# A change to a kernel

A Trainium2 kernel in raw Bass. Each change is traced through the code before it is run; then its result is given, and at the end why.

## The inputs

From the reference program:

~~~python
kernel_name = 'mk_adj_resnorm_d2_adj_r2_bb3e44'
~~~

The reference program's inputs, by name, type and shape:

~~~text
x: float32 [64, 128, 128]
adj: int32 [64, 128, 128]
nodemask: float32 [64, 128]
L0_gnn_a_0: float32 [128, 1]
L0_gnn_a_1: float32 [128, 1]
L0_gnn_a_2: float32 [128, 1]
L0_gnn_a_3: float32 [128, 1]
L1_gnn_W_fwd: float32 [128, 128]
L1_gnn_W_bwd: float32 [128, 128]
L1_gnn_W_loop: float32 [128, 128]
L1_gnn_Wg_fwd: float32 [128, 128]
L1_gnn_Wg_bwd: float32 [128, 128]
L1_gnn_Wg_loop: float32 [128, 128]
L1_gnn_b_fwd: float32 [39, 128]
L1_gnn_b_bwd: float32 [39, 128]
L1_gnn_b_loop: float32 [1, 128]
L1_gnn_bg_fwd: float32 [39, 128]
L1_gnn_bg_bwd: float32 [39, 128]
L1_gnn_bg_loop: float32 [1, 128]
~~~

## The kernel

This version passes the check below. Parts that the changes do not touch are left out, as marked.

~~~python
from contextlib import ExitStack
import concourse.bass as bass
from concourse import mybir
ALU = mybir.AluOpType
ACT = mybir.ActivationFunctionType
F32 = mybir.dt.float32
BF16 = mybir.dt.bfloat16
I32 = mybir.dt.int32
AX_X = mybir.AxisListType.X
AX_XY = mybir.AxisListType.XY
P = 128
G = 4
RING = 4 * G
SLOPE = 0.2
EPS = 1e-5
PENALTY = 2.0 ** 120
NEG_INF = -9000000000000000.0
KINDS = 4
RELATIONS = 40
LOOP, FWD, BWD = range(3)
FLOAT_MAX = 3.0e38
AHEAD = 5
XATS = 4
SIZES = [4] * 16
START = [sum(SIZES[:g]) for g in range(len(SIZES) + 1)]
HALVES = [(0, 1) if n == G else (g % 2,) for g, n in enumerate(SIZES)]
ABSENT_BLOCKS = [4] * 4 + [8] * 6
MASK_BLOCKS = [8] * 8
NORMS_LAG = 4
MERGED = [g for g in range(NORMS_LAG, len(SIZES)) if SIZES[g] == G and SIZES[g - NORMS_LAG] == G]
SPLIT = (len(SIZES) - 2, len(SIZES) - 1)
WEIGHED_BY = "vvppppppssssssss"
RELU_BY = "vvvvssssssssssss"
TURNED_BY = "vvvsssssssssssss"
Y_BY = ["vvsp"] * 11 + ["vsss"] * 5
OUT_BY = ["pppp"] * 10 + ["vvss"] * 3 + ["ssss"] + ["vsvs", "vsvv"]
ORDER = {
    "tensor": """
        products:0 products:1 turn_probs:0 products:2 turn_probs:1 attend:0 products:3 turn_probs:2 products:4
        attend:1 mix_weights:0 products:5 turn_probs:3 turn_y:0 attend:2 turn_probs:4 gates:0 attend:3 sums:0 turn_y:1
        products:6 turn_probs:5 attend:4 gates:1 turn_y:2 products:7 turn_probs:6 attend:5 sums:1 turn_y:3 products:8
        gates:2 attend:6 products:9 sums:2 turn_probs:7 turn_y:4 gates:3 products:10 attend:7 sums:3 turn_probs:8
        turn_y:5 gates:4 products:11 turn_probs:9 attend:8 sums:4 gates:5 turn_y:6 attend:9 products:12 turn_probs:10
        sums:5 gates:6 products:13 turn_probs:11 turn_y:7 sums:6 attend:10 turn_y:8 gates:7 turn_probs:12 attend:11
        sums:7 products:14 attend:12 gates:8 turn_y:9 turn_probs:13 products:15 sums:8 gates:9 attend:13 turn_y:10
        turn_probs:14 sums:9 turn_y:11 gates:10 attend:14 turn_probs:15 sums:10 turn_y:12 gates:11 attend:15 sums:11
        gates:12 turn_y:13 sums:12 gates:13 turn_y:14 sums:13 gates_h0:14 gates_h1:14 turn_y:15 sums_h0:14 gates_h0:15
        sums_h1:14 gates_h1:15 sums_h0:15 sums_h1:15
# ... lines 49 to 55 left out
        tanhs:4 relu_s:11 weigh_s:12 turned_y:5 turned_probs_s:9 y_s:7 exp:10 tanhs:5 weigh_s:13 turned_y:6 exp:11
        relu_s:12 mask:6 turned_probs_s:10 exp:12 tanhs:6 weigh_s:14 relu_s:13 turned_y:7 turned_probs_s:11 y_s:8
        mask:8 y_s:9 turned_y:8 tanhs:7 absent:14 exp:13 turned_probs_s:12 y_s:10 relu_s:14 weigh_s:15 exp:14 tanhs:8
        turned_y:9 turned_probs_s:13 y_s:11 relu_s:15 tanhs:9 mask:10 turned_y:10 turned_probs_s:14 exp:15 y_s:12
        tanhs:10 turned_y:11 mask:12 turned_probs_s:15 y_s:13 tanhs:11 turned_y:12 mask:14 tanhs:12 turned_y:13
        finish_s:10 y_s:14 tanhs:13 turned_y:14 finish_s:11 y_s:15 tanhs_h0:14 tanhs_h1:14 turned_y:15 finish_s:12
        tanhs_h0:15 tanhs_h1:15 finish_s:13 finish_s_h0:14 finish_s_h1:14 finish_s_h0:15
        """,
    "vector": """
        weigh_v:0 weigh_v:1 relu_v:0 scores:0 relu_v:1 scores:1 turned_probs_v:0 relu_v:2 turned_probs_v:1 scores:2
        residual1:0 relu_v:3 turned_probs_v:2 scores:3 stats1:0 scores:4 residual1:1 y_v:0 stats1:1 scores:5
        residual1:2 stats1:2 values:0 y_v:1 residual1:3 residual2:0 stats1:3 y_v:2 scores:6 residual1:4 y_v:3 stats1:4
        stats2:0 values:1 scores:7 residual1:5 residual2:1 stats1:5 scores:8 stats2:1 values:2 y_v:4 residual1:6
        residual2:2 scores:9 stats1:6 stats2:2 y_v:5 values:3 scores:10 residual1:7 stats1:7 residual2:3 stats2:3
        y_v:6 values:4 scores:11 residual1:8 residual2:4 stats1:8 stats2:4 values:5 y_v:7 residual1:9 scores:12
        residual2:5 stats1:9 stats2:5 values:6 y_v:8 scores:13 residual2:6 stats2:6 residual1:10 stats1:10 values:7
        y_v:9 residual1:11 residual2:7 stats1:11 scores:14 stats2:7 y_v:10 values:8 residual1:12 y_v:11 stats1:12
        residual2:8 stats2:8 scores:15 values:9 residual1:13 residual2:9 stats1:13 stats2:9 y_v:12 values:10
        residual1:14 stats1:14 residual2:10 y_v:13 stats2:10 values:11 residual1:15 stats1:15 residual2:11 values:12
# ... lines 75 to 96 left out
def program(nc, x, x_t, adj, adj_rows, a_0, a_all, w, wg_t, b_loop, b_fwd, b_bwd, out):
    n_groups = len(SIZES)
# ... lines 99 to 101 left out
    with ExitStack() as ctx:
        def sb(name, shape, dt=F32):
            return ctx.enter_context(nc.sbuf_tensor(name, shape, dt))
        def ps(name, shape, dt=F32):
            return ctx.enter_context(nc.psum_tensor(name, shape, dt))
        def sem(name):
            return ctx.enter_context(nc.semaphore(name))
        warm = sb("warm", [P, P])
        ident = sb("ident", [P, P])
        penalties = sb("penalties", [P, P], BF16)
# ... lines 112 to 127 left out
        xt_all = inputs[:, xt_at:adj_at].rearrange("p (g d) -> p g d", d=P)
        adj_all = inputs[:, adj_at:adj_at + n_graphs * P].bitcast(I32).rearrange("p (g d) -> p g d", d=P)
        def graphs(g):
            return slice(START[g], START[g + 1])
        def ring(at, n):
            return slice(at % RING, at % RING + n)
        mask = sb("mask", [P, RING, P])
        absent = sb("absent", [P, RING, P], BF16)
# ... lines 136 to 139 left out
        xat = sb("xat", [P, XATS, G, P])
        rel4 = sb("rel4", [P, 2, G, P])
        nscore = sb("nscore", [P, 2, G, P])
        nmax = sb("nmax", [P, 2, G])
# ... lines 144 to 163 left out
        late_shift = sb("late_shift", [P, 2, G])
        out_s = sb("out_s", [P, 2, G, P])
        p_e = ps("p_e", [P, G, P])
        p_ut = ps("p_ut", [P, G, P])
        p_o = ps("p_o", [P, 2, 2, 2 * P])
        p_yt = ps("p_yt", [P, G, P])
        p_hg = ps("p_hg", [P, G, 2, P])
        p_ag = ps("p_ag", [P, G, P])
        first_e = (p_e[:], p_ag[:], p_yt[:], p_hg[:, 2:4].rearrange("p a b d -> p (a b) d"))
        table_loaded = sem("table_loaded")
        warm_ready = sem("warm_ready")
        warmed = sem("warmed")
        w_loaded = sem("w_loaded")
        others_loaded = sem("others_loaded")
        a_loaded = sem("a_loaded")
        b_loaded = sem("b_loaded")
        x_loaded = [sem(f"x_loaded{g}") for g in range(n_groups)]
        xt_loaded = [sem(f"xt_loaded{g}") for g in range(n_groups)]
        adj_loaded = [sem(f"adj_loaded{g}") for g in range(n_groups)]
# ... lines 183 to 187 left out
        w_ready = sem("w_ready")
        sum_done = sem("sum_done")
        general_known = sem("general_known")
        mask_done = sem("mask_done")
        absent_done = sem("absent_done")
        xat_by_v = sem("xat_by_v")
        xat_by_s = sem("xat_by_s")
        xat_by_p = sem("xat_by_p")
        e_done = sem("e_done")
        rel4_by_v = sem("rel4_by_v")
        rel4_by_s = sem("rel4_by_s")
        score_done = sem("score_done")
        exp_done = sem("exp_done")
        tu_done = sem("tu_done")
        ut_by_v = sem("ut_by_v")
        ut_by_s = sem("ut_by_s")
        av_done = sem("av_done")
        rz_done = sem("rz_done")
        r1_done = sem("r1_done")
# ... lines 207 to 270 left out
        first_rel = [1, 2, 2]
# ... lines 272 to 308 left out
        def each_term(eng, b, f, start=None):
            before = 0
            for direction in (LOOP, FWD, BWD):
                if start is not None:
                    start(b, direction)
                with eng.Fori(0, n_rel[direction]) as j:
                    f(b * terms + before + j, direction, j)
                before += n_rel[direction]
# ... lines 317 to 333 left out
        def general_pool(pool):
            pool.wait_ge(general_known, 1)
            found = pool.value_load(general[0:1, 0:1], min_val=0, max_val=1)
            with pool.If(found > 0):
                with pool.Fori(0, 2 * n_graphs) as n:
                    wait_alone(nc.gpsimd, g_mv_ready, n + 1)
                    nc.gpsimd.tensor_scalar(g_var[:], g_mv[:, 1:2], EPS, None, ALU.add).then_inc(g_var_ready, 1)
                    pool.wait_ge(g_var_ready, n + 1)
                    nc.gpsimd.tensor_tensor(g_rstd[:], g_var[:], minus_half[:, 0:1], ALU.pow)\
                        .then_inc(g_rstd_ready, 1)
            pool.nop()
# ... lines 345 to 352 left out
                    def tanh_of_gate(n, direction, j):
                        act.wait_ge(g_gate_in, 3 * (n + 1))
                        nc.scalar.activation(g_tanh[:], g_g[:], ACT.Tanh, scale=0.5).then_inc(g_tanh_ready, 1)
                    each_term(act, b, tanh_of_gate)
            act.nop()
        def general_vector(dve):
            dve.wait_ge(general_known, 1)
            found = dve.value_load(general[0:1, 0:1], min_val=0, max_val=1)
            with dve.If(found > 0):
# ... lines 362 to 367 left out
                with dve.Fori(0, n_graphs) as b:
                    def stats(n):
                        dve.wait_ge(g_res_ready, n)
                        nc.vector.bn_stats(g_stats[:], g_res[:]).then_inc(g_stats_ready, 1)
                        wait_alone(nc.vector, g_stats_ready, n)
                        nc.vector.bn_aggr(g_mv[:], g_stats[:]).then_inc(g_mv_ready, 1)
                        dve.wait_ge(g_rstd_ready, n)
# ... lines 375 to 414 left out
                    def set_relation(b, direction):
                        nc.vector.memset(g_rel[:], float(first_rel[direction])).then_inc(g_rel_set, 1)
                    def term(n, direction, j):
# ... lines 418 to 425 left out
                        dve.wait_ge(g_gate_in, 3 * (n + 1))
                        nc.vector.tensor_scalar(g_rel[:], g_rel[:], 1.0, None, ALU.add).then_inc(g_rel_set, 1)
                        dve.wait_ge(g_tanh_ready, n + 1)
                        nc.vector.scalar_tensor_tensor(out=g_vals[:], in0=g_tanh[:], scalar=1.0, in1=g_h[:],
                                                       op0=ALU.add, op1=ALU.mult).then_inc(g_vals_ready, 1)
                        dve.wait_ge(g_term_made, n + 1)
                        nc.vector.tensor_tensor(g_acc[:], p_ag[:, 0], g_acc[:], ALU.add).then_inc(g_term_added, 1)
                        dve.wait_ge(g_rel_set, n + b * 3 + direction + 2)
                        dve.wait_ge(g_term_added, n + 1)
                    each_term(dve, b, term, set_relation)
                    dve.wait_ge(g_term_added, terms * (b + 1))
                    nc.vector.scalar_tensor_tensor(out=g_res[:], in0=g_acc[:], scalar=0.0, in1=g_y[:],
                                                   op0=ALU.max, op1=ALU.add).then_inc(g_res_ready, 1)
                    stats(2 * b + 2)
                    nc.vector.tensor_scalar(g_out[:], g_res[:], g_mv[:, 0:1], g_rstd[:], ALU.subtract, ALU.mult)\
                        .then_inc(g_out_ready, 1)
            dve.nop()
        def general_tensor(pe):
            pe.wait_ge(general_known, 1)
            found = pe.value_load(general[0:1, 0:1], min_val=0, max_val=1)
            with pe.If(found > 0):
                pe.wait_ge(st2_done, n_graphs // 2)
                pe.wait_ge(others_loaded, 16 * 2)
                for k in range(3):
                    nc.tensor.transpose(p_hg[:, k, 0], w_rows[:, k], ident[:]).then_inc(g_w_made, 1)
                    nc.tensor.matmul(p_hg[:, k, 1], w_rows[:, k], wg_s[:, k], start=True, stop=True)\
                        .then_inc(g_w_made, 1)
                pe.wait_ge(g_w_ready, 3)
                with pe.Fori(0, n_graphs) as b:
                    pe.wait_ge(g_loaded, 32 * (b + 1))
                    nc.tensor.transpose(p_o[:, 1, 0, 0:P], g_x[:], ident[:]).then_inc(g_turned, 1)
                    pe.wait_ge(g_adjf_ready, b + 1)
                    nc.tensor.transpose(p_o[:, 1, 1, 0:P], g_adjf[:, 0], ident[:]).then_inc(g_turned, 1)
                    pe.wait_ge(g_xa_ready, KINDS * (b + 1))
                    for k in range(KINDS):
                        last = nc.tensor.matmul(p_e[:, k], g_xa[:, k], g_xt[:], start=True, stop=True)
                    last.then_inc(g_e_made, 1)
                    pe.wait_ge(g_prob_ready, b + 1)
                    nc.tensor.transpose(p_ut[:, 0], g_prob[:], ident[:]).then_inc(g_prob_turned, 1)
                    pe.wait_ge(g_prob_t_ready, b + 1)
                    nc.tensor.matmul(p_o[:, 0, 0, 0:P], g_prob_t[:], g_x[:], start=True, stop=True).then_inc(g_attended, 1)
                    pe.wait_ge(g_y_ready, b + 1)
                    nc.tensor.transpose(p_yt[:, 0], g_y[:], ident[:]).then_inc(g_y_turned, 1)
                    pe.wait_ge(g_y_t_ready, b + 1)
                    for k in range(3):
                        last = nc.tensor.matmul(p_hg[:, k], g_y_t[:], g_w[:, k], start=True, stop=True)
                    last.then_inc(g_hg_made, 1)
                    def sum_of_relation(n, direction, j):
                        pe.wait_ge(g_vals_ready, n + 1)
                        nc.tensor.matmul(p_ag[:, 0], g_sel[:], g_vals[:], start=True, stop=True)\
                            .then_inc(g_term_made, 1)
# ... lines 477 to 479 left out
        def wait_alone(eng, semaphore, value):
            eng.wait_ge(semaphore, value)
            eng.sem_inc(wait_over[eng], 1)
        def half(h):
            return slice(h * G // 2, (h + 1) * G // 2)
        def part(g, h):
            return half(h) if SIZES[g] == G else slice(0, SIZES[g])
        def made(h, g):
            return sum(h in of for of in HALVES[:max(0, g + 1)])
        def same_place(g, h):
            return (h,) if SIZES[g] == G and SIZES[g - 2] == G else HALVES[g - 2]
        def blocks_of(sizes):
            return [START.index(sum(sizes[:b])) for b in range(len(sizes))]
        def block_at(sizes, g):
            b = blocks_of(sizes).index(g)
            return b, START[g], sizes[b]
        def blocks_for(sizes, g):
            return next(b for b in range(1, len(sizes) + 1) if sum(sizes[:b]) >= START[g + 1])
        def groups_under(at):
            return sum(start < at for start in START[:-1])
        def run(eng, stages):
            steps = [(name, int(g)) for name, g in (s.split(":") for s in ORDER[eng].split())]
            for stage in stages:
                assert [g for name, g in steps if name == stage] == list(groups_of(stage))
            for name, g in steps:
                stages[name](g)
        def groups_of(stage):
            by = stage[-1]
            if stage[:-3] == "finish_s":
                return [g for g in SPLIT if "s" in OUT_BY[g][half(int(stage[-1]))]]
            if stage[-3:] in ("_h0", "_h1"):
                return SPLIT
            if stage in ("gates", "tanhs", "values", "sums", "residual2", "stats2", "store"):
                return [g for g in range(n_groups) if g not in SPLIT]
            if stage == "absent":
                return blocks_of(ABSENT_BLOCKS)
            if stage == "norms":
                return MERGED
            if stage == "norm1":
                return [g for g in range(n_groups) if g not in MERGED]
            if stage == "norm2":
                return [g for g in range(n_groups) if g + NORMS_LAG not in MERGED and g not in SPLIT]
            if stage == "mask":
                return blocks_of(MASK_BLOCKS)
            if stage in ("load_weights", "load_others", "prepare_w", "mix_weights", "evac_weights"):
                return [0]
            if stage.startswith("relu_"):
                return [g for g in range(n_groups) if RELU_BY[g] == by]
            if stage.startswith("turned_probs_"):
                return [g for g in range(n_groups) if TURNED_BY[g] == by]
            if stage.startswith("weigh_"):
                return [g for g in range(n_groups) if WEIGHED_BY[g] == by]
            if stage.startswith("y_"):
                return [g for g in range(n_groups) if by in Y_BY[g]]
            if stage.startswith("finish_"):
                return [g for g in range(n_groups) if by in OUT_BY[g] and g not in SPLIT]
            return range(n_groups)
        def e_bank(g):
            return (first_e[g] if g < len(first_e) else p_e[:])[:, 0:SIZES[g]]
        def o_place(g, i):
            return p_o[:, i // 2 if SIZES[g] == G else g % 2, i % 2]
        def sums_bank(g, h):
            if g in SPLIT:
                return ((p_ag[:, 0:2], p_o[:, 0, :, 0:P]), (p_ut[:, 0:2], p_e[:, 0:2]))[SPLIT.index(g)][h]
            return p_ag[:, part(g, h)]
        def late(g):
            return SPLIT.index(g)
        def late_res(g):
            return xat[:, late(g)]
        def late_out(g):
            return xat[:, 2 + late(g)]
        def summed(g, h=1):
            return g + sum(of < g for of in SPLIT) + (h if g in SPLIT else 0) + 1
        def weighed(by, g):
            return WEIGHED_BY[:max(0, g + 1)].count(by)
        def ut_made(eng, g):
            if "v" in TURNED_BY[:g + 1]:
                eng.wait_ge(ut_by_v, TURNED_BY[:g + 1].count("v"))
            if "s" in TURNED_BY[:g + 1]:
                eng.wait_ge(ut_by_s, TURNED_BY[:g + 1].count("s"))
        def y_made(by, g, i=G - 1):
            return sum(of.count(by) for of in Y_BY[:max(0, g)]) + Y_BY[g][:i + 1].count(by)
        def moved1(g):
            return sum("s" in of or "p" in of for of in Y_BY[:g + 1])
        def shifted1(g):
            return sum("s" in of for of in Y_BY[:g + 1])
        def out_made(by, g):
            return sum(of.count(by) for of in OUT_BY[:max(0, g + 1)])
        def out_groups(by, g):
            return sum(by in of for of in OUT_BY[:max(0, g + 1)])
        def alone2(g):
            return sum(of + NORMS_LAG not in MERGED for of in range(g + 1))
        def normed_half(g, h):
            return alone2(g - 1) + h + 1 + (g == SPLIT[1])
        def shifted2_alone(g):
            return sum("s" in OUT_BY[of] and of + NORMS_LAG not in MERGED for of in range(g + 1))
        def wait_rstd2(eng, g):
            if g + NORMS_LAG in MERGED:
                eng.wait_ge(rstd1_done, g + NORMS_LAG + 1)
            else:
                eng.wait_ge(rstd2_done, alone2(g))
        def graphs_by(by, table, g):
            return [i for i in range(SIZES[g]) if table[g][i] in by]
        def all_y(eng, g):
            if "v" in Y_BY[g]:
                eng.wait_ge(y_by_v, y_made("v", g))
            if "s" in Y_BY[g]:
                eng.wait_ge(y_by_s, y_made("s", g))
            if "p" in Y_BY[g]:
                eng.wait_ge(y_by_p, y_made("p", g))
        def all_out(eng, g):
            if "p" in OUT_BY[g]:
                eng.wait_ge(out_by_p, out_groups("p", g))
            if "v" in OUT_BY[g]:
                eng.wait_ge(out_by_v, out_made("v", g))
            if "s" in OUT_BY[g]:
                eng.wait_ge(out_by_s, out_made("s", g))
        @block.sync
        def _(sp):
            def load_scores(g):
                if g >= AHEAD + 1:
                    sp.wait_ge(e_done, g - AHEAD)
                sp.dma_start(xt_all[:, graphs(g)], x_t[:, graphs(g)]).then_inc(xt_loaded[g], 16)
                sp.dma_start(adj_all[:, graphs(g)], adj_rows[:, graphs(g)]).then_inc(adj_loaded[g], 16)
            def load_values(g):
                sp.dma_start(x_all[:, graphs(g), 0:P], x_v[:, graphs(g)]).then_inc(x_loaded[g], 16)
            def load_weights(g):
                sp.dma_start(w_rows[:, LOOP], w[LOOP]).then_inc(w_loaded, 16)
                sp.dma_start(wg_s[:, LOOP], wg_t[LOOP]).then_inc(w_loaded, 16)
                sp.dma_start(b_rows[:], b_loop).then_inc(b_loaded, 16)
            def load_others(g):
                sp.dma_start(w_rows[:, FWD:], w[FWD:].rearrange("k f d -> f k d")).then_inc(others_loaded, 16)
                sp.dma_start(wg_s[:, FWD:], wg_t[FWD:].rearrange("k f e -> f k e")).then_inc(others_loaded, 16)
            def store_half(g, h):
                for by, made_by in (("v", out_by_v), ("s", out_by_s)):
                    if by in OUT_BY[g][half(h)]:
                        sp.wait_ge(made_by, out_made(by, g - 1) + OUT_BY[g][0:2 * h + 2].count(by))
                sp.dma_start(out_v[:, graphs(g)][:, half(h)], late_out(g)[:, half(h)]).then_inc(stored[g % 2], 16)
            def store(g):
                k, n = g % 2, SIZES[g]
                all_out(sp, g)
                sp.dma_start(out_v[:, graphs(g)], out_s[:, k, 0:n]).then_inc(stored[k], 16)
# ... lines 622 to 640 left out
            def weigh(g):
                pool.wait_ge(a_loaded, 16)
                pool.wait_ge(xt_loaded[g], 16)
                if g >= XATS:
                    pool.wait_ge(e_done, g - XATS + 1)
                n = SIZES[g]
                nc.gpsimd.tensor_tensor(xat[:, g % XATS, 0:n].rearrange("p g d -> p (g d)"),
                                        xt_all[:, graphs(g)].rearrange("p g d -> p (g d)"),
                                        a_col[:].broadcast_to([P, n * P]), ALU.mult).then_inc(xat_by_p, 1)
# ... lines 650 to 685 left out
            def y_p(g):
                k = g % 2
                pool.wait_ge(minus1_done, moved1(g))
                pool.wait_ge(rstd1_done, g + 1)
                if g >= 4:
                    pool.wait_ge(r2_done, g - 3)
                    pool.wait_ge(ty_done, g - 3)
                for i in graphs_by("p", Y_BY, g):
                    nc.gpsimd.tensor_scalar(y[:, g % 4, i], res1[:, k, i], minus1[:, k, i:i + 1],
                                            rs1[:, k, 1, i:i + 1], ALU.add, ALU.mult).then_inc(y_by_p, 1)
# ... lines 696 to 750 left out
            def norm2_half(g, h):
                k = late(g)
                pool.wait_ge(st2_done, START[g] // 2 + h + 1)
                nc.gpsimd.tensor_scalar(late_rs[:, k, 0, half(h)], late_st[:, k, half(h), 2], 1.0 / P, EPS, ALU.mult, ALU.add)\
                    .then_inc(var2_done, 1)
                pool.wait_ge(var2_done, normed_half(g, h))
                nc.gpsimd.tensor_tensor(late_rs[:, k, 1, half(h)], late_rs[:, k, 0, half(h)], minus_half[:, half(h)],
                                        ALU.pow).then_inc(rstd2_done, 1)
# ... lines 759 to 763 left out
        def _(act):
            def absents(g):
                b, at, n = block_at(ABSENT_BLOCKS, g)
                for of in range(g, groups_under(at + n)):
                    act.wait_ge(adj_loaded[of], 16)
                if at >= RING:
                    act.wait_ge(e_done, groups_under(at + n - RING))
                if b == 0:
                    act.wait_ge(const_done, 7)
                nc.scalar.activation(absent[:, ring(at, n)], adj_all[:, at:at + n], ACT.Relu, scale=-1.0, bias=1.0,
                                     accum_out=sums[:, 0, b:b + 1]).then_inc(absent_done, 1)
            def masks(g):
                b, at, n = block_at(MASK_BLOCKS, g)
                for of in range(g, groups_under(at + n)):
                    act.wait_ge(adj_loaded[of], 16)
                if at >= RING:
                    for h in range(2):
                        act.wait_ge(ag_done[h], made(h, groups_under(at + n - RING) - 1))
                nc.scalar.activation(mask[:, ring(at, n)], adj_all[:, at:at + n], ACT.Relu,
                                     accum_out=sums[:, 1, b:b + 1]).then_inc(mask_done, 1)
            def weigh(g):
                act.wait_ge(a_loaded, 16)
                act.wait_ge(xt_loaded[g], 16)
                if g >= XATS:
                    act.wait_ge(e_done, g - XATS + 1)
                nc.scalar.activation(xat[:, g % XATS, 0:SIZES[g]], xt_all[:, graphs(g)], ACT.Copy, scale=a_col[:])\
                    .then_inc(xat_by_s, 1)
            def rel(g):
                k = g % 2
                act.wait_ge(e_done, g + 1)
                if g >= 2:
                    act.wait_ge(score_done, START[g - 1])
                nc.scalar.activation(rel4[:, k, 0:SIZES[g]], e_bank(g), ACT.Relu, scale=1.0 / SLOPE - 1.0).then_inc(rel4_by_s, 1)
            def exps(g):
                k = g % 2
                if g >= 2:
                    act.wait_ge(tu_done, g - 1)
                for i in range(SIZES[g]):
                    act.wait_ge(score_done, START[g] + i + 1)
                    nc.scalar.activation(prob[:, k, i], nscore[:, k, i], ACT.Exp, scale=-1.0,
                                         bias=nmax[:, k, i:i + 1]).then_inc(exp_done, 1)
            def evac_ut(g):
                act.wait_ge(tu_done, g + 1)
                if g >= 2:
                    act.wait_ge(av_done, g - 1)
                nc.scalar.activation(prob_t[:, g % 2, 0:SIZES[g]], p_ut[:, 0:SIZES[g]], ACT.Copy).then_inc(ut_by_s, 1)
            def y_s(g):
                k = g % 2
                act.wait_ge(shift1_done, shifted1(g))
                act.wait_ge(r1_done, START[g + 1])
                if g >= 4:
                    act.wait_ge(r2_done, g - 3)
                    act.wait_ge(ty_done, g - 3)
                for i in graphs_by("s", Y_BY, g):
                    nc.scalar.activation(y[:, g % 4, i], res1[:, k, i], ACT.Identity, scale=rs1[:, k, 1, i:i + 1],
                                         bias=shift1[:, k, i:i + 1]).then_inc(y_by_s, 1)
            def finish_s(g):
                k = g % 2
                if g + NORMS_LAG in MERGED:
                    act.wait_ge(shift1_done, shifted1(g + NORMS_LAG))
                else:
                    act.wait_ge(shift2_done, shifted2_alone(g))
                act.wait_ge(r2_done, summed(g))
                if g >= 2:
                    act.wait_ge(stored[k], 16 * (g // 2))
                for i in graphs_by("s", OUT_BY, g):
                    nc.scalar.activation(out_s[:, k, i], res2[:, k, i], ACT.Identity, scale=rs2[:, k, 1, i:i + 1],
                                         bias=shift2[:, k, i:i + 1]).then_inc(out_by_s, 1)
            def finish_s_half(g, h):
                k, shifts = late(g), out_made("s", g) - out_made("s", SPLIT[0] - 1)
                if h == 0 and "s" in OUT_BY[g][half(1)]:
                    shifts -= 1
                act.wait_ge(late_shift_done, shifts)
                act.wait_ge(rstd2_done, normed_half(g, h))
                act.wait_ge(r2_done, summed(g, h))
                for i in range(2 * h, 2 * h + 2):
                    if OUT_BY[g][i] == "s":
                        nc.scalar.activation(late_out(g)[:, i], late_res(g)[:, i], ACT.Identity, scale=late_rs[:, k, 1, i:i + 1],
                                             bias=late_shift[:, k, i:i + 1]).then_inc(out_by_s, 1)
            def evac_weights(g):
                act.wait_ge(w_pe, 1)
                nc.scalar.activation(w_both[:, 0:P], p_hg[:, 0, 0], ACT.Copy, scale=0.5).then_inc(w_ready, 1)
                nc.scalar.activation(w_both[:, P:2 * P], p_hg[:, 0, 1], ACT.Copy).then_inc(w_ready, 1)
            def evac_yt(g):
                act.wait_ge(ty_done, g + 1)
                if g >= 2:
                    h = HALVES[g - 2][-1]
                    act.wait_ge(hg_done[h], made(h, g - 2))
                nc.scalar.activation(y_t[:, g % 2, 0:SIZES[g]], p_yt[:, 0:SIZES[g]], ACT.Copy, bias=1.0).then_inc(yt_done, 1)
            def tanhs(g, hs=None):
                k = g % 2
                for h in hs or HALVES[g]:
                    act.wait_ge(hg_done[h], made(h, g))
                    if g >= 2:
                        for of in same_place(g, h):
                            act.wait_ge(vals_done[of], made(of, g - 2))
                    nc.scalar.activation(th[:, k, part(g, h)], p_hg[:, half(h), 1], ACT.Tanh, scale=0.5)\
                        .then_inc(tanh_done[h], 1)
# ... lines 862 to 872 left out
        def _(dve):
            nc.vector.memset(warm[:], 0.0).then_inc(warm_ready, 1)
            def weigh(g):
                dve.wait_ge(a_loaded, 16)
                dve.wait_ge(xt_loaded[g], 16)
                if g >= XATS:
                    dve.wait_ge(e_done, g - XATS + 1)
                nc.vector.tensor_scalar(xat[:, g % XATS, 0:SIZES[g]].rearrange("p g d -> p (g d)"),
                                        xt_all[:, graphs(g)].rearrange("p g d -> p (g d)"), a_col[:], None, ALU.mult)\
                    .then_inc(xat_by_v, 1)
            def rel(g):
                dve.wait_ge(e_done, g + 1)
                if g >= 2:
                    dve.wait_ge(score_done, START[g - 1])
                nc.vector.tensor_scalar(rel4[:, g % 2, 0:SIZES[g]], e_bank(g), 0.0, 1.0 / SLOPE - 1.0, ALU.max, ALU.mult)\
                    .then_inc(rel4_by_v, 1)
            def evac_ut(g):
                dve.wait_ge(tu_done, g + 1)
                if g >= 2:
                    dve.wait_ge(av_done, g - 1)
                nc.vector.tensor_copy(prob_t[:, g % 2, 0:SIZES[g]], p_ut[:, 0:SIZES[g]]).then_inc(ut_by_v, 1)
            def scores(g):
                k = g % 2
                if RELU_BY[g] == "s":
                    dve.wait_ge(rel4_by_s, RELU_BY[:g + 1].count("s"))
                else:
                    dve.wait_ge(rel4_by_v, RELU_BY[:g + 1].count("v"))
                if g >= 2:
                    dve.wait_ge(exp_done, START[g - 1])
                for i in range(SIZES[g]):
                    nc.vector.tensor_tensor_reduce(nscore[:, k, i], e_bank(g)[:, i], rel4[:, k, i], -SLOPE, FLOAT_MAX,
                                                   ALU.add, ALU.min, nmax[:, k, i:i + 1]).then_inc(score_done, 1)
            def residual1(g):
                k, n = g % 2, SIZES[g]
                dve.wait_ge(av_done, g + 1)
# ... lines 908 to 915 left out
                for i in range(n):
                    nc.vector.scalar_tensor_tensor(out=res1[:, k, i], in0=o_place(g, i)[:, 0:P],
                                                   scalar=rz[:, k, i:i + 1], in1=x_all[:, START[g] + i, 0:P],
                                                   op0=ALU.mult, op1=ALU.add).then_inc(r1_done, 1)
            def stats1(g):
                k = g % 2
                for i in range(0, SIZES[g], 2):
                    dve.wait_ge(r1_done, START[g] + i + 2)
                    nc.vector.bn_stats(st1[:, k, i:i + 2].rearrange("p a c -> p (a c)"),
                                       res1[:, k, i:i + 2].rearrange("p a d -> p d a")).then_inc(st1_done, 1)
            def y_v(g):
                k = g % 2
                dve.wait_ge(rstd1_done, g + 1)
                dve.wait_ge(st1_done, START[g + 1] // 2)
                if g >= 4:
                    dve.wait_ge(r2_done, g - 3)
                    dve.wait_ge(ty_done, g - 3)
                for i in graphs_by("v", Y_BY, g):
                    nc.vector.scalar_tensor_tensor(out=y[:, g % 4, i], in0=res1[:, k, i], scalar=st1[:, k, i, 1:2],
                                                   in1=rs1[:, k, 1, i:i + 1].broadcast_to([P, P]),
                                                   op0=ALU.subtract, op1=ALU.mult).then_inc(y_by_v, 1)
            def values(g, hs=None):
                k = g % 2
                for h in hs or HALVES[g]:
                    dve.wait_ge(tanh_done[h], made(h, g))
                    if g >= 2:
                        for of in same_place(g, h):
                            dve.wait_ge(ag_done[of], made(of, g - 2))
                    nc.vector.scalar_tensor_tensor(out=vals[:, k, part(g, h)], in0=th[:, k, part(g, h)], scalar=1.0,
                                                   in1=p_hg[:, half(h), 0], op0=ALU.add, op1=ALU.mult)\
                        .then_inc(vals_done[h], 1)
            def residual2(g):
                k, n = g % 2, SIZES[g]
                if g >= 2:
                    all_out(dve, g - 2)
                all_y(dve, g)
                for h in HALVES[g]:
                    dve.wait_ge(ag_done[h], made(h, g))
                nc.vector.scalar_tensor_tensor(out=res2[:, k, 0:n], in0=p_ag[:, 0:n], scalar=0.0, in1=y[:, g % 4, 0:n],
                                               op0=ALU.max, op1=ALU.add).then_inc(r2_done, 1)
            def residual2_half(g, h):
                k = late(g)
                dve.wait_ge(e_done, n_groups)
                all_y(dve, g)
                dve.wait_ge(ag_done[h], made(h, g))
                nc.vector.scalar_tensor_tensor(out=late_res(g)[:, half(h)], in0=sums_bank(g, h), scalar=0.0,
                                               in1=y[:, g % 4, half(h)], op0=ALU.max, op1=ALU.add).then_inc(r2_done, 1)
            def finish_half(g, h):
                k = late(g)
# ... lines 965 to 971 left out
                for i in range(2 * h, 2 * h + 2):
                    if OUT_BY[g][i] == "v":
                        nc.vector.scalar_tensor_tensor(out=late_out(g)[:, i], in0=late_res(g)[:, i],
                                                       scalar=late_st[:, k, i, 1:2],
                                                       in1=late_rs[:, k, 1, i:i + 1].broadcast_to([P, P]),
                                                       op0=ALU.subtract, op1=ALU.mult).then_inc(out_by_v, 1)
            def finish_v(g):
                k = g % 2
                wait_rstd2(dve, g)
                dve.wait_ge(st2_done, START[g + 1] // 2)
                if g >= 2:
                    dve.wait_ge(stored[k], 16 * (g // 2))
                for i in graphs_by("v", OUT_BY, g):
                    nc.vector.scalar_tensor_tensor(out=out_s[:, k, i], in0=res2[:, k, i], scalar=st2[:, k, i, 1:2],
                                                   in1=rs2[:, k, 1, i:i + 1].broadcast_to([P, P]),
                                                   op0=ALU.subtract, op1=ALU.mult).then_inc(out_by_v, 1)
            def stats2(g):
                k = g % 2
                for i in range(0, SIZES[g], 2):
                    dve.wait_ge(r2_done, summed(g, i // 2))
                    nc.vector.bn_stats(st2[:, k, i:i + 2].rearrange("p a c -> p (a c)"),
                                       res2[:, k, i:i + 2].rearrange("p a d -> p d a")).then_inc(st2_done, 1)
            def stats2_half(g, h):
                dve.wait_ge(r2_done, summed(g, h))
                nc.vector.bn_stats(late_st[:, late(g), half(h)].rearrange("p a c -> p (a c)"),
                                   late_res(g)[:, half(h)].rearrange("p a d -> p d a")).then_inc(st2_done, 1)
            run("vector", {"weigh_v": weigh, "relu_v": rel, "turned_probs_v": evac_ut, "scores": scores, "residual1": residual1,
                           "stats1": stats1, "y_v": y_v, "values": values, "residual2": residual2,
                           "stats2": stats2, "finish_v": finish_v,
                           "values_h0": lambda g: values(g, (0,)), "values_h1": lambda g: values(g, (1,)),
                           "residual2_h0": lambda g: residual2_half(g, 0),
                           "residual2_h1": lambda g: residual2_half(g, 1),
                           "stats2_h0": lambda g: stats2_half(g, 0), "stats2_h1": lambda g: stats2_half(g, 1),
                           "finish_v_h0": lambda g: finish_half(g, 0), "finish_v_h1": lambda g: finish_half(g, 1)})
            dve.wait_ge(mask_done, len(MASK_BLOCKS))
            dve.wait_ge(absent_done, len(ABSENT_BLOCKS))
            dve.wait_ge(const_done, 7)
            nc.vector.tensor_reduce(sum_rows[:], sums[:], AX_XY, ALU.add).then_inc(sum_done, 1)
            dve.wait_ge(sum_done, 2)
            nc.vector.tensor_scalar(general[:], p_e[0:1, 0, 0:1], float(x.shape[0] * P * P), None,
# ... lines 1012 to 1014 left out
        def _(pe):
            pe.wait_ge(warm_ready, 1)
            for i in range(9):
                nc.tensor.matmul(p_ag[:, 0], warm[:], warm[:], start=True, stop=True).then_inc(warmed, 1)
            pe.wait_ge(ident_done, 2)
            def products(g):
                k, n = g % XATS, SIZES[g]
                if g == len(first_e):
                    pe.wait_ge(score_done, START[1])
                elif g > len(first_e):
                    pe.wait_ge(score_done, START[g])
                if WEIGHED_BY[g] == "v":
                    pe.wait_ge(xat_by_v, weighed("v", g))
                elif WEIGHED_BY[g] == "s":
                    pe.wait_ge(xat_by_s, weighed("s", g))
                else:
                    pe.wait_ge(xat_by_p, weighed("p", g))
                for i in range(n):
                    nc.tensor.matmul(e_bank(g)[:, i], xat[:, k, i], xt_all[:, START[g] + i], start=(i == 0), stop=False,
                                     skip_group_check=True)
                pe.wait_ge(absent_done, blocks_for(ABSENT_BLOCKS, g))
                nc.tensor.matmul(e_bank(g), penalties[:], absent[:, ring(START[g], n)], start=False, stop=True,
                                 skip_group_check=True).then_inc(e_done, 1)
            def mix_weights(g):
                pe.wait_ge(w_step, 9)
                pe.wait_ge(b_loaded, 16)
                nc.tensor.matmul(p_hg[:, 0], mean_row[:], b_rows[:], start=True, stop=False, skip_group_check=True)
                nc.tensor.matmul(p_hg[:, 0, 0], w_mid[:], ident[:], start=False, stop=False, skip_group_check=True)
                nc.tensor.matmul(p_hg[:, 0, 1], w_mid[:], wg_s[:, LOOP], start=False, stop=True,
                                 skip_group_check=True).then_inc(w_pe, 1)
            def transpose_u(g):
                if g >= 1:
                    ut_made(pe, g - 1)
                for i in range(SIZES[g]):
                    pe.wait_ge(exp_done, START[g] + i + 1)
                    last = nc.tensor.transpose(p_ut[:, i], prob[:, g % 2, i], ident[:])
                last.then_inc(tu_done, 1)
            def attend(g):
                ut_made(pe, g)
                pe.wait_ge(x_loaded[g], 16)
                pe.wait_ge(const_done, 7)
                if g >= 1:
                    alone = SIZES[g] < G and SIZES[g - 1] < G
                    pe.wait_ge(r1_done, START[g - 1] if alone else START[g])
                for i in range(SIZES[g]):
                    last = nc.tensor.matmul(o_place(g, i)[:, 0:P + 1], prob_t[:, g % 2, i], x_all[:, START[g] + i],
                                            start=True, stop=True)
                last.then_inc(av_done, 1)
            def transpose_y(g):
                if g >= 1:
                    pe.wait_ge(yt_done, g)
                else:
                    pe.wait_ge(score_done, START[3])
                for i in range(SIZES[g]):
                    if Y_BY[g][i] == "v":
# ... lines 1070 to 1076 left out
            def gates(g, hs=None):
                if g == 0:
                    pe.wait_ge(w_ready, 2)
                pe.wait_ge(yt_done, g + 1)
                for h in hs or HALVES[g]:
                    if made(h, g - 1):
                        pe.wait_ge(vals_done[h], made(h, g - 1))
                    elif h == 1:
                        pe.wait_ge(score_done, START[4])
                    for i in range(2):
                        last = nc.tensor.matmul(p_hg[:, 2 * h + i], y_t[:, g % 2, part(g, h)][:, i], w_both[:],
                                                start=True, stop=True)
                    last.then_inc(hg_done[h], 1)
            def neighbours(g, hs=None):
                pe.wait_ge(mask_done, blocks_for(MASK_BLOCKS, g))
                for h in hs or HALVES[g]:
                    if g == 0:
                        pe.wait_ge(score_done, START[2])
                    elif (g, h) == (SPLIT[0], 1):
                        pe.wait_ge(r1_done, n_graphs)
                    elif (g, h) == (SPLIT[1], 0):
                        ut_made(pe, n_groups - 1)
                    elif (g, h) == (SPLIT[1], 1):
                        pe.wait_ge(score_done, n_graphs)
                    else:
                        pe.wait_ge(r2_done, g)
                    pe.wait_ge(vals_done[h], made(h, g))
                    for i in range(2):
                        at = part(g, h).start + i
                        last = nc.tensor.matmul(sums_bank(g, h)[:, i], mask[:, (START[g] + at) % RING],
                                                vals[:, g % 2, at], start=True, stop=True)
                    last.then_inc(ag_done[h], 1)
            run("tensor", {"turn_probs": transpose_u, "turn_y": transpose_y, "products": products, "attend": attend,
                           "mix_weights": mix_weights, "gates": gates, "sums": neighbours,
                           "gates_h0": lambda g: gates(g, (0,)), "gates_h1": lambda g: gates(g, (1,)),
                           "sums_h0": lambda g: neighbours(g, (0,)), "sums_h1": lambda g: neighbours(g, (1,))})
            pe.wait_ge(sum_done, 1)
            nc.tensor.matmul(p_e[0:1, 0, 0:1], sum_rows[:], ones_col[:], start=True, stop=True)\
                .then_inc(sum_done, 1)
            general_tensor(pe)
def kernel(x, adj, nodemask, L0_gnn_a_0, L0_gnn_a_1, L0_gnn_a_2, L0_gnn_a_3,
           L1_gnn_W_fwd, L1_gnn_W_bwd, L1_gnn_W_loop, L1_gnn_Wg_fwd, L1_gnn_Wg_bwd, L1_gnn_Wg_loop,
# ... lines 1119 to 1122 left out
    def rows(a):
        return np.swapaxes(np.asarray(a), 0, 1)
    def turned(a):
        return np.asarray(a).T
    def b_and_bg(b, bg):
        return np.concatenate([b, bg], axis=1)
# ... lines 1129 to 1139 left out
    aps = {name: nc.dram_tensor(name, a.shape, mybir.dt.from_np(a.dtype), kind="ExternalInput").ap()
           for name, a in arrays.items()}
    out = nc.dram_tensor("out", arrays["x"].shape, F32, kind="ExternalOutput").ap()
# ... lines 1143 to 1146 left out
~~~

## The check

Each version is built for the chip and then run in the instruction-level simulator with its race detector on. The run must end, and the outputs must be finite and agree with the reference within bounds. A version can fail by a data race, a semaphore race, a deadlock, NaN or inf, wrong values, a read of memory that it has not written, or a refusal by the build. The simulator fills memory that was never written with NaN and refuses most reads of bytes that still belong to an earlier tile.

## Change 1, to the kernel above

~~~diff
--- before.py
+++ after.py
@@ -36,7 +36,7 @@
 OUT_BY = ["pppp"] * 10 + ["vvss"] * 3 + ["ssss"] + ["vsvs", "vsvv"]
 ORDER = {
     "tensor": """
-        products:0 products:1 turn_probs:0 products:2 turn_probs:1 attend:0 products:3 turn_probs:2 products:4
+        products_h0:0 products_h1:0 products:1 turn_probs:0 products:2 turn_probs:1 attend:0 products:3 turn_probs:2 products:4
         attend:1 mix_weights:0 products:5 turn_probs:3 turn_y:0 attend:2 turn_probs:4 gates:0 attend:3 sums:0 turn_y:1
         products:6 turn_probs:5 attend:4 gates:1 turn_y:2 products:7 turn_probs:6 attend:5 sums:1 turn_y:3 products:8
         gates:2 attend:6 products:9 sums:2 turn_probs:7 turn_y:4 gates:3 products:10 attend:7 sums:3 turn_probs:8
@@ -62,7 +62,7 @@
         tanhs_h0:15 tanhs_h1:15 finish_s:13 finish_s_h0:14 finish_s_h1:14 finish_s_h0:15
         """,
     "vector": """
-        weigh_v:0 weigh_v:1 relu_v:0 scores:0 relu_v:1 scores:1 turned_probs_v:0 relu_v:2 turned_probs_v:1 scores:2
+        weigh_v:0 weigh_v:1 relu_v_h0:0 scores_h0:0 relu_v_h1:0 scores_h1:0 relu_v:1 scores:1 turned_probs_v:0 relu_v:2 turned_probs_v:1 scores:2
         residual1:0 relu_v:3 turned_probs_v:2 scores:3 stats1:0 scores:4 residual1:1 y_v:0 stats1:1 scores:5
         residual1:2 stats1:2 values:0 y_v:1 residual1:3 residual2:0 stats1:3 y_v:2 scores:6 residual1:4 y_v:3 stats1:4
         stats2:0 values:1 scores:7 residual1:5 residual2:1 stats1:5 scores:8 stats2:1 values:2 y_v:4 residual1:6
@@ -170,6 +170,7 @@
         p_hg = ps("p_hg", [P, G, 2, P])
         p_ag = ps("p_ag", [P, G, P])
         first_e = (p_e[:], p_ag[:], p_yt[:], p_hg[:, 2:4].rearrange("p a b d -> p (a b) d"))
+        first_halves = (p_e[:, 0:2], p_hg[:, 0])
         table_loaded = sem("table_loaded")
         warm_ready = sem("warm_ready")
         warmed = sem("warmed")
@@ -194,6 +195,8 @@
         xat_by_s = sem("xat_by_s")
         xat_by_p = sem("xat_by_p")
         e_done = sem("e_done")
+        first_e_half = sem("first_e_half")
+        first_rel4_half = sem("first_rel4_half")
         rel4_by_v = sem("rel4_by_v")
         rel4_by_s = sem("rel4_by_s")
         score_done = sem("score_done")
@@ -505,6 +508,10 @@
                 stages[name](g)
         def groups_of(stage):
             by = stage[-1]
+            if stage[:-3] in ("products", "relu_v", "scores"):
+                return [0]
+            if stage in ("products", "scores"):
+                return range(1, n_groups)
             if stage[:-3] == "finish_s":
                 return [g for g in SPLIT if "s" in OUT_BY[g][half(int(stage[-1]))]]
             if stage[-3:] in ("_h0", "_h1"):
@@ -524,7 +531,7 @@
             if stage in ("load_weights", "load_others", "prepare_w", "mix_weights", "evac_weights"):
                 return [0]
             if stage.startswith("relu_"):
-                return [g for g in range(n_groups) if RELU_BY[g] == by]
+                return [g for g in range(1, n_groups) if RELU_BY[g] == by]
             if stage.startswith("turned_probs_"):
                 return [g for g in range(n_groups) if TURNED_BY[g] == by]
             if stage.startswith("weigh_"):
@@ -886,6 +893,21 @@
                     dve.wait_ge(score_done, START[g - 1])
                 nc.vector.tensor_scalar(rel4[:, g % 2, 0:SIZES[g]], e_bank(g), 0.0, 1.0 / SLOPE - 1.0, ALU.max, ALU.mult)\
                     .then_inc(rel4_by_v, 1)
+            def first_rel(h):
+                if h == 0:
+                    dve.wait_ge(first_e_half, 1)
+                else:
+                    dve.wait_ge(e_done, 1)
+                nc.vector.tensor_scalar(rel4[:, 0, half(h)], first_halves[h], 0.0, 1.0 / SLOPE - 1.0, ALU.max,
+                                        ALU.mult).then_inc(rel4_by_v if h else first_rel4_half, 1)
+            def first_scores(h):
+                if h == 0:
+                    dve.wait_ge(first_rel4_half, 1)
+                else:
+                    dve.wait_ge(rel4_by_v, 1)
+                for i in range(2 * h, 2 * h + 2):
+                    nc.vector.tensor_tensor_reduce(nscore[:, 0, i], first_halves[h][:, i - 2 * h], rel4[:, 0, i], -SLOPE, FLOAT_MAX,
+                                                   ALU.add, ALU.min, nmax[:, 0, i:i + 1]).then_inc(score_done, 1)
             def evac_ut(g):
                 dve.wait_ge(tu_done, g + 1)
                 if g >= 2:
@@ -995,7 +1017,9 @@
                 dve.wait_ge(r2_done, summed(g, h))
                 nc.vector.bn_stats(late_st[:, late(g), half(h)].rearrange("p a c -> p (a c)"),
                                    late_res(g)[:, half(h)].rearrange("p a d -> p d a")).then_inc(st2_done, 1)
-            run("vector", {"weigh_v": weigh, "relu_v": rel, "turned_probs_v": evac_ut, "scores": scores, "residual1": residual1,
+            run("vector", {"weigh_v": weigh, "relu_v": rel, "turned_probs_v": evac_ut, "scores": scores,
+                           "relu_v_h0": lambda g: first_rel(0), "relu_v_h1": lambda g: first_rel(1),
+                           "scores_h0": lambda g: first_scores(0), "scores_h1": lambda g: first_scores(1), "residual1": residual1,
                            "stats1": stats1, "y_v": y_v, "values": values, "residual2": residual2,
                            "stats2": stats2, "finish_v": finish_v,
                            "values_h0": lambda g: values(g, (0,)), "values_h1": lambda g: values(g, (1,)),
@@ -1035,8 +1059,17 @@
                 pe.wait_ge(absent_done, blocks_for(ABSENT_BLOCKS, g))
                 nc.tensor.matmul(e_bank(g), penalties[:], absent[:, ring(START[g], n)], start=False, stop=True,
                                  skip_group_check=True).then_inc(e_done, 1)
+            def first_products(h):
+                pe.wait_ge(xat_by_v, 1)
+                for i in range(2 * h, 2 * h + 2):
+                    nc.tensor.matmul(first_halves[h][:, i - 2 * h], xat[:, 0, i], xt_all[:, i], start=(i == 2 * h), stop=False,
+                                     skip_group_check=True)
+                pe.wait_ge(absent_done, blocks_for(ABSENT_BLOCKS, 0))
+                nc.tensor.matmul(first_halves[h], penalties[:], absent[:, half(h)], start=False, stop=True,
+                                 skip_group_check=True).then_inc(e_done if h else first_e_half, 1)
             def mix_weights(g):
                 pe.wait_ge(w_step, 9)
+                pe.wait_ge(score_done, START[1])
                 pe.wait_ge(b_loaded, 16)
                 nc.tensor.matmul(p_hg[:, 0], mean_row[:], b_rows[:], start=True, stop=False, skip_group_check=True)
                 nc.tensor.matmul(p_hg[:, 0, 0], w_mid[:], ident[:], start=False, stop=False, skip_group_check=True)
@@ -1106,7 +1139,8 @@
                         last = nc.tensor.matmul(sums_bank(g, h)[:, i], mask[:, (START[g] + at) % RING],
                                                 vals[:, g % 2, at], start=True, stop=True)
                     last.then_inc(ag_done[h], 1)
-            run("tensor", {"turn_probs": transpose_u, "turn_y": transpose_y, "products": products, "attend": attend,
+            run("tensor", {"turn_probs": transpose_u, "turn_y": transpose_y, "products": products,
+                           "products_h0": lambda g: first_products(0), "products_h1": lambda g: first_products(1), "attend": attend,
                            "mix_weights": mix_weights, "gates": gates, "sums": neighbours,
                            "gates_h0": lambda g: gates(g, (0,)), "gates_h1": lambda g: gates(g, (1,)),
                            "sums_h0": lambda g: neighbours(g, (0,)), "sums_h1": lambda g: neighbours(g, (1,))})
~~~

### Trace

1. The diff, hunk by hunk.
   - ORDER tensor: `products:0` becomes `products_h0:0 products_h1:0`.
   - ORDER vector: `relu_v:0 scores:0` becomes `relu_v_h0:0 scores_h0:0 relu_v_h1:0 scores_h1:0`.
   - `first_halves = (p_e[:, 0:2], p_hg[:, 0])`: PSUM homes for graphs 0-1 and 2-3.
   - New semaphores `first_e_half` and `first_rel4_half`.
   - `groups_of`: new returns for the half stages, for `products`/`scores`, and for `relu_`.
   - `first_rel(h)` and `first_scores(h)` on the vector engine: `rel4`, `nscore`, `nmax` slot 0.
   - The vector `run` table gains four names.
   - `first_products(h)` on the tensor engine. `mix_weights` gains `pe.wait_ge(score_done, START[1])`.
   - The tensor `run` table gains two names.

2. Build-time bookkeeping. `run` asserts that each stage's steps equal `groups_of(stage)`. For "products_h0", `stage[:-3]` is "products", giving [0]. For "relu_v_h1" it is "relu_v", and for "scores_h0" it is "scores"; both give [0]. Plain "relu_v" cuts to "rel" and "scores" to "sco", so neither is caught by mistake. "products" and "scores" return 1..15, matching strings that lost only their 0 entry. `RELU_BY` is "vvvv" then twelve "s"; from 1 this gives [1, 2, 3] for "relu_v" and still 4..15 for "relu_s". The asserts hold.

3. Does `def first_rel(h)` break the list `first_rel = [1, 2, 2]`? `general_vector` reads `float(first_rel[direction])`. That function sits in the body of `program`, and the new def is local to the vector block's `_(dve)`. Python scoping is lexical, so `general_vector` keeps the list. The names do not collide.

4. Banks. `p_e` is 4·128·4 = 2048 bytes, one bank. `p_hg` is 4·2·128·4 = 4096 bytes, two banks: indices 0-1 in its first, 2-3 in its second. All PSUM tensors sum to 1+1+2+1+2+1 = 8 banks, unchanged. `p_hg[:, 0]` is [P, 2, P], 1024 bytes of the first `p_hg` bank, and `first_e[3]` takes the second. The halves therefore lie in different banks, so the vector engine reading half 0 in `p_e` does not meet the tensor engine writing half 1.

5. Accumulation, run by hand. h=0: i=0 has start=True and i=1 start=False; the penalty matmul over 256 columns has start=False. By the Trainium skill's PSUM page, the start matmul clears the bits of its whole bank and sets its own columns; the second finds clear bits and overwrites; the third adds to both. h=1: i=2 has start=True at `p_hg[:, 0][:, 0]`, i=3 lands in `[:, 1]`, then the penalty. Does a start in one half erase the other's partial sum? The banks differ, so it does not. Every read column was written first.

6. Operands of `first_products`. `xat[:, 0, i]` comes from `weigh_v:0`; `xat_by_v` at 1 is exactly that, as `WEIGHED_BY[0]` is "v" and group 1 makes it 2. `weigh` waited for `xt_loaded[0]`, so `xt_all[:, 0..3]` is covered. `absent[:, half(h)]` is slots 0-1 or 2-3 of block 0, whose size is 4; `blocks_for(ABSENT_BLOCKS, 0)` is 1. The penalties reach the engine through `const_done` 7, for which block 0 of `absents` waits. Shapes agree: output [P, 2, P], moving [P, 2, P].

7. Count of `e_done`. h=0 increments only `first_e_half`; h=1 makes `e_done` 1; `products:1` makes it 2; the last makes it 16. Does a consumer treating `e_done >= 1` as "group 0 finished" miss h=0? The Trainium skill's TensorE page states that matmuls start and end in program order, so h=1's final matmul ends after all of h=0. `weigh` for g=4 (slot 0, waits `e_done` 1) is covered. Absent block at 16 with n=8 waits `groups_under(8)` = 2, which covers it too.

8. Vector halves. `first_rel(0)` waits `first_e_half` 1, then writes `rel4[:, 0, 0:2]` and raises `first_rel4_half`. `first_scores(0)` waits for that, so the same-engine read after write is fenced. `first_rel(1)` waits `e_done` 1, writes `rel4[:, 0, 2:4]` and makes `rel4_by_v` 1, for which `first_scores(1)` waits. `relu_v:1` makes it 2, and `scores:1` waits for `RELU_BY[:2].count("v")` = 2. The last, `relu_v:3`, makes 4. One incrementer stands behind each value. Each instruction has one PSUM tensor input, the other being SBUF or absent. `score_done` still rises by four, in graph order, so `exps(0)` waiting i+1 gets the right graph.

9. Reuse of `p_e`. `products:4` waits `score_done` >= `START[1]` = 4. The fourth increment comes from `scores_h1`, behind both score reads of `p_e` in vector order; the relu read of `p_e` is covered by `first_rel4_half`. The bank is free. Slot 0 of `rel4` is rewritten by `relu_v:2`, which also waits `score_done` 4.

10. Reuse of the first `p_hg` bank is the riskiest place. The next writer is `mix_weights`, on `p_hg[:, 0]`. Could it overwrite graphs 2-3 before their scores are read? Its queue position after `attend:1` is followed now by `pe.wait_ge(score_done, START[1])`, value 4, which is the last `scores_h1` read; the relu read precedes that through `rel4_by_v`. Then `evac_weights` reads after `w_pe`, and `gates:0` h=0 waits `w_ready` 2. `gates:0` h=1 touches the other bank and still waits `score_done` 16. `products:3` also touches only the other bank.

11. Does the added wait deadlock? The scores of group 0 need `products_h0/h1`, `weigh_v:0`, `relu_v_h0/h1` and `absent:0`, none of which waits for `mix_weights`. `products_h1` waits for nothing on the vector engine beyond `weigh_v:0`, which stands before `relu_v_h0`. `attend:0` needs `turned_probs_v:0`, after `scores:1`; that needs `products:1`, queued earlier. No cycle appears.

12. `prepare_w` is left out whole and `residual1` in part; the printed counters keep the same values, and nothing printed puts an earlier writer on the first `p_hg` bank. Two semaphores join a list whose total cannot be formed, and the growth is small.

13. Weighing: no fault was found in stage tables, accumulation, counts or bank reuse. The riskiest access is half 1 in `p_hg[:, 0]`, closed by `pe.wait_ge(score_done, START[1])` in `mix_weights`. The version is expected to pass.

Verdict before the run: it passes the check (chance of passing: 91 in 100).

### Result

The version passed the check.

## Why change 1 passed

A near version failed with a data race:

~~~text
PsumBankConflict: PSUM bank conflict (core 0): DVE READ(p_e) and the earlier PE WRITE(p_e) both use PSUM bank 0, partitions 0-31, and nothing orders them: the earlier instruction is PE instruction #15 and engine DVE is only synchronized with PE instructions through #12.
Prior Instruction I-2279 :  PE Matmult wait:S[absent_done]>=1 out=[dt.float32@p_e_set+256:[[512, 128], [1, 256]]] in=[dt.bfloat16@absent_set+256:[[2048, 128], [1, 256]], dt.bfloat16@penalties_set:[[128, 128], [1, 128]]] start_tensor_calc=False stop_tensor_calc=True tile_size=(128, 128) tile_position=(0, 0)  update:S[e_done]++1
[cut]
~~~

From that version to this one:

~~~diff
--- before.py
+++ after.py
@@ -171,4 +171,5 @@
         p_ag = ps("p_ag", [P, G, P])
         first_e = (p_e[:], p_ag[:], p_yt[:], p_hg[:, 2:4].rearrange("p a b d -> p (a b) d"))
+        first_halves = (p_e[:, 0:2], p_hg[:, 0])
         table_loaded = sem("table_loaded")
         warm_ready = sem("warm_ready")
@@ -898,5 +899,5 @@
                 else:
                     dve.wait_ge(e_done, 1)
-                nc.vector.tensor_scalar(rel4[:, 0, half(h)], e_bank(0)[:, half(h)], 0.0, 1.0 / SLOPE - 1.0, ALU.max,
+                nc.vector.tensor_scalar(rel4[:, 0, half(h)], first_halves[h], 0.0, 1.0 / SLOPE - 1.0, ALU.max,
                                         ALU.mult).then_inc(rel4_by_v if h else first_rel4_half, 1)
             def first_scores(h):
@@ -906,5 +907,5 @@
                     dve.wait_ge(rel4_by_v, 1)
                 for i in range(2 * h, 2 * h + 2):
-                    nc.vector.tensor_tensor_reduce(nscore[:, 0, i], e_bank(0)[:, i], rel4[:, 0, i], -SLOPE, FLOAT_MAX,
+                    nc.vector.tensor_tensor_reduce(nscore[:, 0, i], first_halves[h][:, i - 2 * h], rel4[:, 0, i], -SLOPE, FLOAT_MAX,
                                                    ALU.add, ALU.min, nmax[:, 0, i:i + 1]).then_inc(score_done, 1)
             def evac_ut(g):
@@ -1062,11 +1063,12 @@
                 pe.wait_ge(xat_by_v, 1)
                 for i in range(2 * h, 2 * h + 2):
-                    nc.tensor.matmul(e_bank(0)[:, i], xat[:, 0, i], xt_all[:, i], start=(i == 2 * h), stop=False,
+                    nc.tensor.matmul(first_halves[h][:, i - 2 * h], xat[:, 0, i], xt_all[:, i], start=(i == 2 * h), stop=False,
                                      skip_group_check=True)
                 pe.wait_ge(absent_done, blocks_for(ABSENT_BLOCKS, 0))
-                nc.tensor.matmul(e_bank(0)[:, half(h)], penalties[:], absent[:, half(h)], start=False, stop=True,
+                nc.tensor.matmul(first_halves[h], penalties[:], absent[:, half(h)], start=False, stop=True,
                                  skip_group_check=True).then_inc(e_done if h else first_e_half, 1)
             def mix_weights(g):
                 pe.wait_ge(w_step, 9)
+                pe.wait_ge(score_done, START[1])
                 pe.wait_ge(b_loaded, 16)
                 nc.tensor.matmul(p_hg[:, 0], mean_row[:], b_rows[:], start=True, stop=False, skip_group_check=True)
~~~

The place most easily broken is the overlap that the split creates: the vector engine reads half 0 while the tensor engine writes half 1. `first_rel(0)` waits only for `first_e_half`, raised by half 0's penalty matmul, so nothing orders its read, or `first_scores(0)`'s, against half 1.

`first_halves = (p_e[:, 0:2], p_hg[:, 0])` keeps this right. `p_e` fills one 2 KiB bank; `p_hg[:, 0]` lies in another.

The near version put both halves in `e_bank(0)`. Its message names a DVE read of `p_e` and PE #15, a write of 256 columns at `p_e_set+256`: half 1's penalty matmul. DVE was synchronized through #12. Nine warm matmuls plus three for half 0 make 12, and three more make 15. The reader is half 0's relu or a half 0 score; the message does not say which. Disjoint columns did not help: the message's rule, also the Trainium skill's on PSUM, is bank and quadrant, not address.

The new home is safe too. The next printed writer of that bank, `mix_weights`, waits `score_done` for 4, after the last `scores_h1` read. `turn_probs:0`, earlier on the same queue, already waits for four `exp_done`, each behind a `score_done`, so that wait repeats an order. Its removal was not run.

On a chip. No chip run of this version is shown, and a pass in the simulator leaves that open.

The trace in hindsight. The forecast was right. 

Step 4 decided it: the two halves lie in different banks, so the reads of half 0 never meet the writes of half 1. Step 13 ranked another place first, the reuse of the `p_hg` bank, which step 10 had closed soundly. The near run shows that step 4's question was the one that bites.

The result settles for the simulator the left-out lines of `prepare_w` and `residual1` in step 12, and the semaphore growth that could not be summed there.

To carry over. When a PSUM producer is split so that a reader starts on the first part early, check that the later parts go to another bank or quadrant, or that a wait orders them against the reader, on either side; disjoint columns of one bank and quadrant are not enough.
